# Start-up rework: first activation load issued early, padding rows filled by DMA, weight-transpose setup interleaved with the first token preparation, and gate/up matmuls reordered by chunk

A Trainium2 kernel in raw Bass, reviewed for correctness before it was run.

## The reference

~~~python
import numpy as np
import jax
import jax.numpy as jnp
def _softmax(x, axis=-1):
    return jax.nn.softmax(x, axis=axis)
def _gelu(x):
    return jax.nn.gelu(x, approximate=True)
def _silu(x):
    return jax.nn.silu(x)
def _sigmoid(x):
    return jax.nn.sigmoid(x)
def _layernorm(x, axis=-1, eps=1e-05):
    m = jnp.mean(x, axis=axis, keepdims=True)
    v = jnp.var(x, axis=axis, keepdims=True)
    return (x - m) / jnp.sqrt(v + eps)
def _scatter_add(tgt, idx, src, axis=0):
    return tgt.at[idx].add(src)
def _segment_sum(src, seg, n):
    return jax.ops.segment_sum(src, seg, n)
kernel_name = 'mk_prb_d1_jaxref_r8_21286a'
def setup_inputs(seed: int=0):
    np.random.seed(seed)
    _w = jnp.asarray
    def _L0_attn_setup():
        import jax, jax.numpy as jnp
        import numpy as np
        import math
        N_HEAD = 16
        N_EMBD = 128
        HEAD_DIM = N_EMBD // N_HEAD
        ROPE_BASE = 10000.0
        def _rope_cos_sin(T, dh, dtype):
            inv_freq = 1.0 / ROPE_BASE ** (jnp.arange(0, dh, 2, dtype=jnp.float32) / dh)
            freqs = jnp.arange(T, dtype=jnp.float32)[:, None] * inv_freq[None, :]
            cos = jnp.repeat(jnp.cos(freqs), 2, axis=-1).astype(dtype)
            sin = jnp.repeat(jnp.sin(freqs), 2, axis=-1).astype(dtype)
            return (cos, sin)
        def _apply_rope(x, cos, sin):
            x_even = x[..., ::2]
            x_odd = x[..., 1::2]
            x_rot = jnp.stack((-x_odd, x_even), axis=-1).reshape(x.shape)
            return x * cos + x_rot * sin
        key = jax.random.key(seed)
        k1, k2, k3 = jax.random.split(key, 3)
        B, T, C = (2, 256, N_EMBD)
        x = jax.random.normal(k1, (B, T, C), dtype=jnp.float32)
        Wqkv = jax.random.normal(k2, (C, 3 * C), dtype=jnp.float32) * (1.0 / math.sqrt(C))
        Wproj = jax.random.normal(k3, (C, C), dtype=jnp.float32) * (1.0 / math.sqrt(C))
        return {'x': x, 'Wqkv': Wqkv, 'Wproj': Wproj}
    _L0_attn_in = _L0_attn_setup()
    def _L0_ffn_setup():
        import jax, jax.numpy as jnp
        import numpy as np
        B, T, D = (2, 256, 128)
        DCD = 512
        RET = 128
        NEXP = 512
        NKEYS = 64
        H = 4
        KPH = 8
        key = jax.random.key(seed)
        ks = jax.random.split(key, 10)
        s = lambda k, shape, scale: jax.random.normal(k, shape, jnp.float32) * scale
        return {'hidden_states': jax.random.normal(ks[0], (B, T, D), jnp.float32), 'Wg': s(ks[1], (D, DCD), 0.02), 'bg': jnp.zeros((DCD,), jnp.float32), 'Wu': s(ks[2], (D, DCD), 0.02), 'bu': jnp.zeros((DCD,), jnp.float32), 'Wd': s(ks[3], (DCD, D), 0.02), 'bd': jnp.zeros((D,), jnp.float32), 'Wq': s(ks[4], (D, RET * H), 0.02), 'keys': s(ks[5], (H, NKEYS, 2, RET // 2), 0.02), 'down_embed': s(ks[6], (NEXP, D), 0.02), 'up_embed': s(ks[7], (NEXP, D), 0.02)}
    _L0_ffn_in = _L0_ffn_setup()
    _d = {'L0_attn_x': _L0_attn_in['x'], 'L0_attn_Wqkv': _L0_attn_in['Wqkv'], 'L0_attn_Wproj': _L0_attn_in['Wproj'], 'L0_ffn_Wg': _L0_ffn_in['Wg'], 'L0_ffn_bg': _L0_ffn_in['bg'], 'L0_ffn_Wu': _L0_ffn_in['Wu'], 'L0_ffn_bu': _L0_ffn_in['bu'], 'L0_ffn_Wd': _L0_ffn_in['Wd'], 'L0_ffn_bd': _L0_ffn_in['bd'], 'L0_ffn_Wq': _L0_ffn_in['Wq'], 'L0_ffn_keys': _L0_ffn_in['keys'], 'L0_ffn_down_embed': _L0_ffn_in['down_embed'], 'L0_ffn_up_embed': _L0_ffn_in['up_embed']}
    _x0 = _d['L0_attn_x']
    _d['L0_attn_x'] = jax.random.normal(jax.random.fold_in(jax.random.key(seed), 1), (4, 1024, 128), dtype=_x0.dtype)
    del _x0
    return _d
def reference(L0_attn_x, L0_attn_Wqkv, L0_attn_Wproj, L0_ffn_Wg, L0_ffn_bg, L0_ffn_Wu, L0_ffn_bu, L0_ffn_Wd, L0_ffn_bd, L0_ffn_Wq, L0_ffn_keys, L0_ffn_down_embed, L0_ffn_up_embed):
    def _L0_attn_ref(x, Wqkv, Wproj):
        import jax, jax.numpy as jnp
        import numpy as np
        import math
        N_HEAD = 16
        N_EMBD = 128
        HEAD_DIM = N_EMBD // N_HEAD
        ROPE_BASE = 10000.0
        def _rope_cos_sin(T, dh, dtype):
            inv_freq = 1.0 / ROPE_BASE ** (jnp.arange(0, dh, 2, dtype=jnp.float32) / dh)
            freqs = jnp.arange(T, dtype=jnp.float32)[:, None] * inv_freq[None, :]
            cos = jnp.repeat(jnp.cos(freqs), 2, axis=-1).astype(dtype)
            sin = jnp.repeat(jnp.sin(freqs), 2, axis=-1).astype(dtype)
            return (cos, sin)
        def _apply_rope(x, cos, sin):
            x_even = x[..., ::2]
            x_odd = x[..., 1::2]
            x_rot = jnp.stack((-x_odd, x_even), axis=-1).reshape(x.shape)
            return x * cos + x_rot * sin
        B, T, C = x.shape
        H, Dh = (N_HEAD, HEAD_DIM)
        qkv = x @ Wqkv
        q, k, v = jnp.split(qkv, 3, axis=-1)
        Q = q.reshape(B, T, H, Dh).transpose(0, 2, 1, 3)
        K = k.reshape(B, T, H, Dh).transpose(0, 2, 1, 3)
        V = v.reshape(B, T, H, Dh).transpose(0, 2, 1, 3)
        cos, sin = _rope_cos_sin(T, Dh, x.dtype)
        Q = _apply_rope(Q, cos, sin)
        K = _apply_rope(K, cos, sin)
        scores = jnp.einsum('bhqd,bhkd->bhqk', Q, K) / math.sqrt(Dh)
        causal = jnp.tril(jnp.ones((T, T), dtype=bool))
        scores = jnp.where(causal, scores, jnp.finfo(scores.dtype).min)
        attn = jax.nn.softmax(scores, axis=-1)
        y = jnp.einsum('bhqk,bhkd->bhqd', attn, V)
        y = y.transpose(0, 2, 1, 3).reshape(B, T, C)
        return y @ Wproj
    def _L0_ffn_ref(hidden_states, Wg, bg, Wu, bu, Wd, bd, Wq, keys, down_embed, up_embed):
        import jax, jax.numpy as jnp
        import numpy as np
        B, T, D = (2, 256, 128)
        DCD = 512
        RET = 128
        NEXP = 512
        NKEYS = 64
        H = 4
        KPH = 8
        b, t, d = hidden_states.shape
        q = (hidden_states @ Wq).reshape(b, t, 2, H, RET // 2)
        sim = jnp.einsum('btphn,hkpn->pbthk', q, keys)
        sc, ix = jax.lax.top_k(sim, KPH)
        sx, sy = (sc[0], sc[1])
        ixx, ixy = (ix[0], ix[1])
        all_sc = (sx[..., :, None] + sy[..., None, :]).reshape(b, t, H, KPH * KPH)
        all_ix = (ixx[..., :, None] * NKEYS + ixy[..., None, :]).reshape(b, t, H, KPH * KPH)
        scores, pk = jax.lax.top_k(all_sc, KPH)
        idx = jnp.take_along_axis(all_ix, pk, axis=-1)
        de = down_embed[idx]
        ue = up_embed[idx]
        w = jnp.einsum('btd,bthkd->bthk', hidden_states, de)
        w = jax.nn.silu(w) * jax.nn.softmax(scores, axis=-1)
        experts_states = jnp.einsum('bthk,bthkd->btd', w, ue)
        mlp = jax.nn.silu(hidden_states @ Wg + bg) * (hidden_states @ Wu + bu) @ Wd + bd
        return mlp + experts_states
    x = L0_attn_x
    xn = _layernorm(x, axis=-1)
    x = x + _L0_attn_ref(xn, L0_attn_Wqkv, L0_attn_Wproj) + _L0_ffn_ref(xn, L0_ffn_Wg, L0_ffn_bg, L0_ffn_Wu, L0_ffn_bu, L0_ffn_Wd, L0_ffn_bd, L0_ffn_Wq, L0_ffn_keys, L0_ffn_down_embed, L0_ffn_up_embed)
    return x
_drawn_inputs = setup_inputs
def setup_inputs(seed=0):
    import zlib
    import numpy as np
    out = dict(_drawn_inputs(seed))
    spreads = {'L0_ffn_bg': (0.0, 0.8), 'L0_ffn_bu': (0.0, 0.8), 'L0_ffn_bd': (0.0, 0.1)}
    factors = {'L0_ffn_Wg': 4.415,
     'L0_ffn_Wu': 4.352,
     'L0_ffn_Wd': 3.952,
     'L0_ffn_Wq': 8.0,
     'L0_ffn_keys': 8.0,
     'L0_ffn_down_embed': 7.042,
     'L0_ffn_up_embed': 7.631}
    for name, (base, spread) in spreads.items():
        noise = np.random.default_rng([zlib.crc32(name.encode()), seed]).standard_normal(out[name].shape)
        drawn = base * np.exp(spread * noise) if base else spread * noise
        out[name] = jnp.asarray(drawn.astype(out[name].dtype))
    for name, factor in factors.items():
        out[name] = (out[name] * factor).astype(out[name].dtype)
    return out
~~~

## The kernel before

This version passed the check below.

Parts that the change does not touch are left out, as marked.

~~~python
import numpy as np
import concourse.bass as bass
from concourse import mybir
from contextlib import ExitStack
F32 = mybir.dt.float32
BF16 = mybir.dt.bfloat16
ALU = mybir.AluOpType
ACT = mybir.ActivationFunctionType
AX = mybir.AxisListType
START = 1
B, T, D = 4, 1024, 128
H, DH = 16, 8
F = 512
NEXP, NKEYS, RH, KPH = 512, 64, 4, 8
HALF = D // 2
P = 128
NT = T // P
CHUNK = 512
NC = T // CHUNK
TPC = CHUNK // P
NF = F // P
PAIRS = H // 2
GROUPS = H // 4
XI = NEXP // NKEYS
TERMS = [(0, 0), (0, 1), (1, 0), (0, 2), (1, 1), (2, 0)]
KQ = len(TERMS) * DH
ROWS = P // 2
SCALE = float(DH) ** -0.5
MASKED = -1.0e30
EPS = 1e-5
NCAND = 20
# ... lines 32 to 41 left out
STAGES_A = 2 * NC
EXP_UNITS = []
# ... lines 44 to 47 left out
UNITS = len(EXP_UNITS)
PRODS = UNITS // 4
CHUNK1 = GROUPS * TPC * 4
STAGE_STARTS = [0, CHUNK1 // 2, CHUNK1, (CHUNK1 + UNITS) // 2]
NRING = 4
NSB = 2
# ... lines 54 to 57 left out
COPIERS = ("scalar", "vector")
COPIED_BY = {k: "scalar" for k in ("negmaxT", "sim", "down", "gate", "yT")}
COPIED_BY.update({k: "vector" for k in ("max", "xT", "qkv", "parts", "up", "experts", "y", "outT")})
SUMS = [("hidden", c, NF - 1) for c in range(NC)] + [("out", c, NF) for c in range(NC)]
NSUM = len(SUMS)
RETRIEVAL = [("sim", 0), ("top", 1.5), ("cand", 2.5), ("best", 3.5), ("dif", 4.3), ("weights", 5),
             ("zsum", 6.2), ("zinv", 7), ("keep", 9), ("inside", 14), ("clip", 15)]
STAGES = [kind for kind, _ in RETRIEVAL]
PREPARE = ("ln", "xn", "xT", "qkv", "split", "parts", "gate", "up")
EARLY = 14
PHASES = [("A", len(max_units(0)) + EARLY, 0.75), ("P", UNITS, 0.85), ("M", 2 * NC * NF, 1.35)]
MAX_BY = [0, 6, 46, 108]
RETRIEVE_AT = [("M", 9.5, 0), ("A", 5, 0), ("P", 4, 0), ("P", 24, 0), ("P", 46, 0), ("P", 68, 2), ("P", 90, 2),
               ("P", 112, 2)]
EXPERTS_AT = (43, 136)
PREP_AT, PREP_STEP = 92, 10
def build_slots():
# ... lines 75 to 81 left out
    total = now
    def put(phase, step, *tasks):
        slots.setdefault((phase, step), []).extend(tasks)
    def put_at(time, *tasks):
        time %= total
        _, phase, k = next((e for e in line if e[0] >= time), line[0])
# ... lines 88 to 125 left out
    put("P", CHUNK1 + 26, ("outT", 0))
    put("M", 3, ("yT", 1))
    put("M", 8, ("outT", 1))
    put("P", PREP_AT - 20, ("ln",))
    for c in range(NC):
        put("P", PREP_AT - 12 + 4 * c, ("xn", c))
        put("P", PREP_AT - 8 + 4 * c, ("xT", c))
    for n in range(NT + 1):
        at = PREP_AT + PREP_STEP * n
        if n >= 1:
            put("P", at - 2, ("split", n - 1))
        if n < NT:
            put("P", at, ("qkv", n))
        if n >= 1:
            put("P", at + 2, ("parts", n - 1))
    for k in range(NC * NF):
        slots.setdefault(("M", k), []).insert(0, ("gate", k // NF, k % NF))
        slots.setdefault(("M", NC * NF + k), []).insert(0, ("up", k // NF, k % NF))
    return slots
SLOTS = build_slots()
ALONE = [("ln",), ("xn", 0), ("xT", 0), ("xn", 1), ("xT", 1)]
for _n in range(NT + 1):
    if _n < NT:
        ALONE.append(("qkv", _n))
    if _n >= 1:
        ALONE += [("split", _n - 1), ("parts", _n - 1)]
def is_next(phase, t):
    return t[0] in PREPARE or phase == "M" and t[0] in STAGES
class Pass:
    def __init__(self, i, j, base=0, copy_base=None):
        self.i, self.j = i, j
        self.base = base
        self.copy_base = copy_base or {r: 0 for r in COPIERS}
# ... lines 159 to 170 left out
FIRST = Pass(None, 0)
FULL = Pass(0, 1)
# ... lines 173 to 176 left out
LAST = Pass(B - 1, None, *bases(B - 1))
class Steps:
    def __init__(self, engine, sem, per_pass):
        self.engine, self.sem, self.per, self.base, self.n, self.first = engine, sem, per_pass, 0, 0, 0
    def begin(self, p):
# ... lines 182 to 184 left out
        self.n = 0
    def mark(self, ins):
        ins.then_inc(self.sem, 1)
        self.n += 1
        return self.n
# ... lines 190 to 194 left out
def build(nc, x, wqkv, wproj, wg, bg, wu, bu, wd, bd, wq, keys, down, up, rope, out):
    ctx = ExitStack()
    with ctx:
        def sb(name, shape, dt=F32):
            return ctx.enter_context(nc.sbuf_tensor(name, shape, dt))
        def sem(name):
            return ctx.enter_context(nc.semaphore(name))
        parts_dram = nc.dram_tensor("parts_scratch", (2, 3, P, T), BF16, kind="Internal").ap()
        negmax_dram = nc.dram_tensor("negmax_scratch", (2, 2, 3, PAIRS // 2, T), BF16, kind="Internal").ap()
# ... lines 204 to 206 left out
        mask_kq = sb("mask_kq", [P, P], BF16)
        rope_sb = sb("rope_sb", [P, 2, NT, DH])
        wqkv_sb = sb("wqkv_sb", [P, 3 * D])
        wproj_sb = sb("wproj_sb", [P, D])
        wg_sb = sb("wg_sb", [P, F])
        wu_sb = sb("wu_sb", [P, F])
        wd_sb = sb("wd_sb", [P, NF, D])
        up_sb = sb("up_sb", [P, NF, D])
        downT = sb("downT", [P, NEXP])
        wsim = sb("wsim", [P, 2, RH, NKEYS])
        bg_sb = sb("bg_sb", [P, NF])
        bu_sb = sb("bu_sb", [P, NF])
        bd_sb = sb("bd_sb", [P, 1])
        half_neg = sb("half_neg", [P, NT])
        eps = sb("eps", [P, NT])
        zero_rows = sb("zero_rows", [3, 1, T], BF16)
        carrier = sb("carrier", [P, 1])
        NPT = 3
        pT = sb("pT", [P, NPT, 4, CHUNK])
        wq_sb = pT[:, 0, 0, :].rearrange("p (h a n) -> p h a n", h=RH, a=2)
        keys_sb = pT[0:NKEYS, 0, 1, :].rearrange("p (h a n) -> p h a n", h=RH, a=2)
        down_sb = pT[:, 0, 2, :].rearrange("p (t d) -> p t d", t=NF)
        wqT = sb("wqT", [P, P])
        keysT = sb("keysT", [P, NKEYS])
        xin = sb("xin", [P, NT, D])
        stats = sb("stats", [P, NT, 6])
        meanvar = sb("meanvar", [P, NT, 2])
        vareps = sb("vareps", [P, NT])
        rstd = sb("rstd", [P, NT])
        xn = sb("xn", [P, NT, D])
        xnT_next = sb("xnT_next", [P, T])
# ... lines 238 to 247 left out
        VW = (H - 1) * (DH + 1) + 32
# ... lines 249 to 270 left out
        ND = RH * (KPH + XI + NKEYS)
# ... lines 272 to 280 left out
        inside1 = sb("inside1", [P, 1])
        clipped = sb("clipped", [P, 1])
        coef = sb("coef", [P, TPC, NEXP])
        hidden_sum = sb("hidden_sum", [P, NC, CHUNK])
        oT = sb("oT", [P, CHUNK])
        xres = sb("xres", [P, TPC, D])
        osb = sb("osb", [P, TPC, D])
        sum_bank = ctx.enter_context(nc.psum_tensor("sum_bank", [P, CHUNK], F32))
        ring = ctx.enter_context(nc.psum_tensor("ring", [P, NRING, CHUNK], F32))
        sbank = ctx.enter_context(nc.psum_tensor("sbank", [P, NSB, CHUNK], F32))
        ybank = ctx.enter_context(nc.psum_tensor("ybank", [P, CHUNK], F32))
        ringb = [ring[:, k, :].bitcast(BF16) for k in range(NRING)]
        weights_loaded = sem("weights_loaded")
        consts_made = sem("consts_made")
        pool_setup = sem("pool_setup")
        setup_filled = sem("setup_filled")
        setup_copied = sem("setup_copied")
        x_loaded = sem("x_loaded")
        res_loaded = sem("res_loaded")
        stats_done = sem("stats_done")
        var_ready = sem("var_ready")
        rstd_ready = sem("rstd_ready")
        xn_ready = sem("xn_ready")
        ring_filled = sem("ring_filled")
        ring_copied_scalar = sem("ring_copied_scalar")
        ring_copied_vector = sem("ring_copied_vector")
        ring_copied = {"scalar": ring_copied_scalar, "vector": ring_copied_vector}
        sum_filled = sem("sum_filled")
        sum_read = sem("sum_read")
        qk_copied = sem("qk_copied")
        rot_ready = sem("rot_ready")
# ... lines 312 to 337 left out
        NLOAD = 15
        NCONST = 11
        NSTACK = (len(TERMS) * 2 + 1) * 2
        SETUP = [downT[:, t * P:(t + 1) * P] for t in range(NF)]
        for h in range(RH):
            SETUP += [wqT[:, :], keysT[:, :], wsim[:, 0, h, :], wsim[:, 1, h, :]]
        def filled(e, p, t):
            e.wait_ge(ring_filled, START + p.base + p.ring[t] + 1)
        def filled_before(e, p, t=None):
            e.wait_ge(ring_filled, START + p.base + (p.ring[t] + 1 if t else 0))
        def copied(e, p, t):
            e.wait_ge(ring_copied[COPIED_BY[t[0]]], START + p.copy_base[COPIED_BY[t[0]]] + p.nth[t])
        def bank_of(p, t):
            return ring[:, p.ring[t] % NRING, :]
        @block.sync
        def _(sp):
            for dst, src in [
                (wqkv_sb[:, :], wqkv), (wproj_sb[:, :], wproj), (wg_sb[:, :], wg), (wu_sb[:, :], wu),
                (wd_sb[:, :, :], wd.rearrange("(t p) c -> p t c", p=P)),
                (up_sb[:, :, :], up.rearrange("(t p) c -> p t c", p=P)),
                (down_sb[:, :, :], down.rearrange("(t p) c -> p t c", p=P)),
                (wq_sb[:, :, 0, :], wq[:, 0:RH * HALF].rearrange("d (h n) -> d h n", h=RH)),
                (wq_sb[:, :, 1, :], wq[:, RH * HALF:].rearrange("d (h n) -> d h n", h=RH)),
                (keys_sb[:, :, :, :], keys.rearrange("h k a n -> k h a n")),
                (bg_sb[:, :], bg.rearrange("(t p) -> p t", p=P)),
                (bu_sb[:, :], bu.rearrange("(t p) -> p t", p=P)),
                (bd_sb[:, :], bd.rearrange("(p a) -> p a", a=1)),
                (rope_sb[:, 0, :, :], rope[0].rearrange("(n p) d -> p n d", p=P)),
                (rope_sb[:, 1, :, :], rope[1].rearrange("(n p) d -> p n d", p=P)),
            ]:
                sp.dma_start(dst, src, allow_slow_non_contiguous=True).then_inc(weights_loaded, 16)
            for s in (x_loaded, res_loaded, parts_stored, parts_loaded, negmax_stored, negmax_loaded,
                      out_stored, xnT_moved, v_moved):
                sp.sem_inc(s, START)
            def load_rows(dst, batch, n0, n1, loaded):
                sp.dma_start(dst, batch[:, :, n0:n1, :].rearrange("b p n d -> (b p) n d")).then_inc(loaded, 16)
            def run(p, rows, next_rows, out_rows):
                i, j = p.i, p.j
                if j is not None:
                    sp.wait_ge(xn_ready, START + j * NT)
                    load_rows(xin[:, :, :], next_rows, 0, NT, x_loaded)
                if i is not None:
                    sp.wait_ge(ring_copied_vector, START + p.copy_base["vector"])
                    load_rows(xres[:, :, :], rows, 0, TPC, res_loaded)
                    for st in range(STAGES_A):
                        c, half = st // 2, st % 2
                        cols = slice(c * CHUNK, (c + 1) * CHUNK)
                        if st == STAGES_A - 1:
                            copied(sp, p, ("outT", 0))
                            sp.dma_start(out_rows[:, :, 0:TPC, :].rearrange("b p n d -> (b p) n d"), osb[:, :, :])\
                                .then_inc(out_stored, 16)
                            load_rows(xres[:, :, :], rows, TPC, NT, res_loaded)
                        copied(sp, p, ("negmaxT", st))
                        sp.dma_start(negmax_dram[half].rearrange("h s j t -> (h s j) t")[:, cols], negmaxT[:, :])\
                            .then_inc(negmax_stored, 16)
                        sp.wait_ge(negmax_stored, START + (i * STAGES_A + st + 1) * 16)
                        for hh in range(2):
                            r = HALF * hh + KQ
                            sp.dma_start(qs[r:r + 3, half * PAIRS // 2:(half + 1) * PAIRS // 2, cols],
                                         negmax_dram[half, hh][:, :, cols]).then_inc(negmax_loaded, 16)
                if j is not None:
                    filled(sp, p, ("qkv", NT - 1))
                    sp.dma_start(xnT[:, :], xnT_next[:, :]).then_inc(xnT_moved, 16)
                    copied(sp, p, ("parts", NT - 1))
                    for s in range(3):
                        for a in range(2):
                            sp.dma_start(parts_dram[a, s], partsT[:, a, s, :]).then_inc(parts_stored, 16)
                    sp.wait_ge(scores_filled, START + j * UNITS)
                    sp.dma_start(qs[KQ:KQ + 3, :, :], zero_rows[:, :, :].to_broadcast([3, PAIRS, T]))\
                        .then_inc(parts_loaded, 16)
                    sp.wait_ge(parts_stored, START + (j + 1) * (6 * 16))
                    for t, pair in enumerate(TERMS):
                        for a, dst in ((0, qs), (1, ks)):
                            for hh in range(2):
                                src = parts_dram[a, pair[a]].rearrange("(j h d) t -> h d j t", h=2, d=DH)[hh]
                                r = HALF * hh + DH * t
                                sp.dma_start(dst[r:r + DH, :, :], src).then_inc(parts_loaded, 16)
                    for hh in range(1, 2):
                        r = HALF * hh + KQ
                        sp.dma_start(qs[r:r + 3, :, :], zero_rows[:, :, :].to_broadcast([3, PAIRS, T])).then_inc(parts_loaded, 16)
                    sp.wait_ge(probs_used, START + j * PRODS)
                    sp.dma_start(vaug[:, :, :], vaug_next[:, :, :]).then_inc(v_moved, 16)
                if i is not None:
                    copied(sp, p, ("outT", 1))
                    sp.dma_start(out_rows[:, :, TPC:NT, :].rearrange("b p n d -> (b p) n d"), osb[:, :, :])\
                        .then_inc(out_stored, 16)
            run(FIRST, None, x_v[0:1], None)
            with sp.Fori(0, B - 1) as i:
                run(loop_pass(i), x_v[bass.ds(i, 1)], x_v[bass.ds(i + 1, 1)], o_v[bass.ds(i, 1)])
            run(LAST, x_v[B - 1:B], None, o_v[B - 1:B])
            sp.wait_ge(out_stored, START + B * NC * 16)
        @block.gpsimd
        def _(pool):
            g = nc.gpsimd
            for m in (ident, identb, mask_qk, mask_kq):
                g.memset(m[:, :], 0.0).then_inc(pool_setup, 1)
            pool.wait_ge(pool_setup, 4)
            for m in (ident, identb):
                g.affine_select(out=m[:, :], in_=m[:, :], pattern=[[-1, P]], compare_op=ALU.not_equal, fill=1.0,
                                base=0, channel_multiplier=1).then_inc(consts_made, 1)
            g.affine_select(out=mask_qk[:, :], in_=mask_qk[:, :], pattern=[[-1, P]], compare_op=ALU.is_ge,
                            fill=MASKED, base=0, channel_multiplier=1).then_inc(consts_made, 1)
            g.affine_select(out=mask_kq[:, :], in_=mask_kq[:, :], pattern=[[1, P]], compare_op=ALU.is_ge,
                            fill=MASKED, base=0, channel_multiplier=-1).then_inc(consts_made, 1)
            g.memset(half_neg[:, :], -0.5).then_inc(consts_made, 1)
            g.memset(eps[:, :], EPS).then_inc(consts_made, 1)
            g.memset(negmax_pad[:, :, :], 0.0).then_inc(consts_made, 1)
            g.memset(ks[:, :, :], 1.0).then_inc(consts_made, 1)
            g.memset(qs[:, :, :], 0.0).then_inc(consts_made, 1)
            g.memset(zero_rows[:, :, :], 0.0).then_inc(consts_made, 1)
            g.memset(vaug_next[:, :, :], 0.0).then_inc(pool_setup, 1)
            pool.wait_ge(pool_setup, 5)
            g.memset(vheads[:, :, :, DH:DH + 1], 1.0).then_inc(consts_made, 1)
            pool.wait_ge(weights_loaded, 16 * NLOAD)
            pool.wait_ge(consts_made, NCONST)
            for s in (var_ready, rstd_ready, rot_ready, pairs_ready, weighed, coef_ready, pool_steps):
                pool.sem_inc(s, START)
            steps = Steps(pool, pool_steps, 3 * NT)
            def task(p, phase, t):
                kind, n, b = t[0], t[-1] if len(t) == 2 else 0, p.batch(phase, t)
                if kind == "ln":
                    pool.wait_ge(stats_done, START + (b + 1) * NT)
                    pool.wait_ge(xn_ready, START + b * NT)
                    g.tensor_tensor(vareps[:, :], meanvar[:, :, 1], eps[:, :], ALU.add).then_inc(var_ready, 1)
                    pool.wait_ge(var_ready, START + b + 1)
                    g.tensor_tensor(rstd[:, :], vareps[:, :], half_neg[:, :], ALU.pow).then_inc(rstd_ready, 1)
                elif kind == "qkv":
                    pool.wait_ge(qk_copied, START + b * NT + n + 1)
                    pool.wait_ge(parts_ready, START + b * NT + max(n - 1, 0))
                    sin = rope_sb[:, 1, n:n + 1, :].rearrange("p o (e t) -> p o e t", t=2)
                    a2 = qk[:, n % 2, :, :].rearrange("p h (e t) -> p h e t", t=2)
# ... lines 469 to 473 left out
                elif kind == "sim":
                    copied(pool, p, ("sim", n))
                    pool.wait_ge(kept_ready, START + (b * NT + n) * RH)
                    for h in range(RH):
                        g.tensor_tensor(ssum[:, h, :, :],
# ... lines 479 to 481 left out
                elif kind == "zinv":
                    pool.wait_ge(zinv_ready, START + b * NT + n + 1)
                    k = steps.mark(g.tensor_tensor(
                        exz[:, :, :], edif[:, RH * KPH:RH * (KPH + XI)].rearrange("p (h i) -> p h i", h=RH),
# ... lines 486 to 493 left out
                elif kind == "clip":
                    pool.wait_ge(kept_ready, START + (b * NT + n + 1) * RH)
                    k = steps.mark(g.tensor_tensor(coef4[:, 0:2, :], coef4[:, 0:2, :], coef4[:, 2:4, :], ALU.add))
                    steps.need(k)
                    filled_before(pool, p, ("experts", n // TPC - 1, NF - 1) if n >= TPC else None)
                    c = n % TPC
                    pool.wait_ge(clipped_ready, START + b * NT + n + 1)
                    k = steps.mark(g.tensor_tensor(coef[:, c, :], coef4[:, 0, :], coef4[:, 1, :], ALU.add))
                    steps.need(k)
                    g.tensor_tensor(coef[:, c, NEXP - 1:NEXP], coef[:, c, NEXP - 1:NEXP], clipped[:, :], ALU.add)\
                        .then_inc(coef_ready, 1)
                    pool.wait_ge(coef_ready, START + b * NT + n + 1)
            def run(p):
                steps.begin(p)
                for phase, k, tasks in p.steps:
                    for t in tasks:
                        task(p, phase, t)
                steps.end(p)
            run(FIRST)
            with pool.Fori(0, B - 1) as i:
                run(loop_pass(i))
            run(LAST)
        @block.scalar
        def _(act):
            a = nc.scalar
            for n, dst in enumerate(SETUP):
                act.wait_ge(setup_filled, n + 1)
                a.activation(dst, sum_bank[:, 0:dst.shape[-1]], ACT.Copy).then_inc(setup_copied, 1)
            act.wait_ge(weights_loaded, 16 * NLOAD)
            act.wait_ge(consts_made, NCONST)
            for s in (yT4_ready, edif_ready, probs_ready, ring_copied_scalar, sum_read):
                act.sem_inc(s, START)
            def task(p, phase, t):
                kind, b = t[0], p.batch(phase, t)
                if t in p.ring and COPIED_BY[kind] == "scalar":
                    filled(act, p, t)
                    bank = bank_of(p, t)
                if kind == "negmaxT":
                    act.wait_ge(negmax_stored, START + (b * STAGES_A + t[1]) * 16)
                    a.activation(negmaxT[:, :], ringb[p.ring[t] % NRING][0:3 * H // 2, 0:CHUNK], ACT.Copy)\
                        .then_inc(ring_copied_scalar, 1)
                elif kind == "sim":
                    n = t[1]
                    act.wait_ge(dif_ready, START + b * NT + n)
                    act.wait_ge(pairs_ready, START + (b * NT + n) * RH)
                    a.activation(sim[:, :, :], bank.rearrange("p (g k) -> p g k", k=NKEYS), ACT.Copy)\
                        .then_inc(ring_copied_scalar, 1)
                elif kind == "weights":
                    n = t[1]
                    act.wait_ge(dif_ready, START + b * NT + n + 1)
                    act.wait_ge(weighed, START + (b * NT + n) * RH)
                    a.activation(edif[:, :], dif[:, :], ACT.Exp).then_inc(edif_ready, 1)
                elif kind == "ycopy":
                    k = t[1] * GROUPS + t[2]
                    act.wait_ge(probs_used, START + b * PRODS + last_product(t[1], t[2]) + 1)
                    filled_before(act, p, ("y", (k - 1) // GROUPS, (k - 1) % GROUPS) if k else None)
                    a.activation(yT4[:, :], ybank[:, :], ACT.Copy).then_inc(yT4_ready, 1)
                elif kind == "down":
                    a.activation(sexp[:, t[1], t[2], :], bank, ACT.Silu).then_inc(ring_copied_scalar, 1)
                elif kind == "gate":
                    _, c, f = t
                    if p.i is not None:
                        act.wait_ge(sum_filled, START + p.i * NSUM + SUMS.index(("out", c, NF)) + 1)
                    a.activation(sgate[:, c, f, :], bank, ACT.Silu, bias=bg_sb[:, f:f + 1])\
                        .then_inc(ring_copied_scalar, 1)
                elif kind == "yT":
                    a.activation(yT[:, :], bank, ACT.Copy).then_inc(ring_copied_scalar, 1)
                elif t in SUMS and kind == "hidden":
                    act.wait_ge(sum_filled, START + b * NSUM + SUMS.index(t) + 1)
                    a.activation(hidden_sum[:, t[1], :], sum_bank[:, :], ACT.Identity, bias=bd_sb[:, 0:1])\
                        .then_inc(sum_read, 1)
            def exponentials(p, n):
                prod, gr, kt, h, q0 = EXP_UNITS[n]
                act.wait_ge(scores_filled, START + p.i * UNITS + n + 1)
                act.wait_ge(probs_used, START + p.i * PRODS + max(prod + 1 - NPT, 0))
                a.activation(pT[:, prod % NPT, h % 4, q0:CHUNK], sbank[:, n % NSB, q0:CHUNK], ACT.Exp,
                             scale=SCALE).then_inc(probs_ready, 1)
            def run(p):
                for phase, k, tasks in p.steps:
# ... lines 573 to 581 left out
        def _(dve):
            v = nc.vector
            TOP_STEPS = 1 + 2 * RH + 4 + 2 + RH + 2
# ... lines 585 to 589 left out
            def choose(p, phase, t):
# ... lines 591 to 608 left out
                elif kind == "best":
                    dve.wait_ge(edif_ready, START + b * NT + n)
                    steps.need(steps.n)
                    o = RH * KPH
# ... lines 613 to 623 left out
                elif kind == "zsum":
                    dve.wait_ge(edif_ready, START + b * NT + n + 1)
                    steps.mark(v.tensor_reduce(zsum[:, :],
                                               edif[:, 0:RH * KPH].rearrange("p (h r) -> p h r", h=RH),
# ... lines 628 to 647 left out
            def prepare(p, b, t):
# ... lines 649 to 669 left out
                elif kind == "qkv":
# ... lines 671 to 675 left out
                    steps.mark(v.tensor_tensor(rot_a[:, n % 2, :, :],
                                               src[:, 0:2 * D].rearrange("p (h d) -> p h d", d=DH),
                                               rope_sb[:, 0, n:n + 1, :].to_broadcast([P, 2 * H, DH]), ALU.mult))
                    dve.wait_ge(v_moved, START + 16 * b)
                    v.tensor_copy(vheads[:, n, :, 0:DH], src[:, 2 * D:3 * D].rearrange("p (h d) -> p h d", d=DH))\
                        .then_inc(ring_copied_vector, 1)
# ... lines 682 to 699 left out
                elif kind == "parts":
                    dve.wait_ge(parts_stored, START + b * (6 * 16))
                    filled(dve, p, t)
                    v.tensor_copy(partsT[:, :, :, n * P:(n + 1) * P].rearrange("p a s t -> p (a s) t"),
                                  ringb[p.ring[t] % NRING][:, 0:6 * P].rearrange("p (a t) -> p a t", t=P))\
                        .then_inc(ring_copied_vector, 1)
            def task(p, phase, t):
# ... lines 707 to 729 left out
                elif kind == "outT":
                    c = t[1]
                    dve.wait_ge(res_loaded, START + 16 * (b * NC + c + 1))
                    dve.wait_ge(out_stored, START + 16 * (b * NC + c))
                    v.tensor_tensor(osb[:, :, :], bank.rearrange("p (n d) -> p n d", d=D), xres[:, :, :],
                                    ALU.add).then_inc(ring_copied_vector, 1)
                elif t in SUMS and kind == "out":
                    dve.wait_ge(sum_filled, START + b * NSUM + SUMS.index(t) + 1)
                    v.tensor_tensor(oT[:, :], sum_bank[:, :], hidden_sum[:, t[1], :], ALU.add).then_inc(sum_read, 1)
                elif kind == "up":
                    _, c, f = t
# ... lines 741 to 773 left out
            def run(p):
                steps.begin(p)
                for phase, k, tasks in p.steps:
                    for t in tasks:
                        task(p, phase, t)
                steps.end(p)
            run(FIRST)
            with dve.Fori(0, B - 1) as i:
                run(loop_pass(i))
            run(LAST)
        @block.tensor
        def _(pe):
            t_ = nc.tensor
            pe.wait_ge(weights_loaded, 16 * NLOAD)
            pe.wait_ge(consts_made, NCONST)
            n = 0
            def setup_done(ins):
                nonlocal n
                ins.then_inc(setup_filled, 1)
                n += 1
                pe.wait_ge(setup_copied, n)
            for t in range(NF):
                setup_done(t_.transpose(sum_bank[:, 0:P], down_sb[:, t, :], ident[:, :]))
            for h in range(RH):
                setup_done(t_.transpose(sum_bank[:, 0:P], wq_sb[:, h, :, :].rearrange("p a n -> p (a n)"), ident[:, :]))
                setup_done(t_.transpose(sum_bank[:, 0:NKEYS], keys_sb[:, h, :, :].rearrange("k a n -> k (a n)"), ident[0:NKEYS, 0:NKEYS]))
                for s in range(2):
                    r = slice(HALF * s, HALF * (s + 1))
                    setup_done(t_.matmul(sum_bank[:, 0:NKEYS], wqT[r, :], keysT[r, :], start=True, stop=True))
            for s in (ring_filled, sum_filled, scores_filled, probs_used):
                pe.sem_inc(s, START)
            def tokens(c):
                return slice(c * CHUNK, (c + 1) * CHUNK)
            def task(p, phase, t):
                kind, b = t[0], p.batch(phase, t)
                if kind in ("hidden", "out"):
                    c, e = t[1:]
                    last = next(u for u in SUMS if u[:2] == t[:2])
                    if e == 0:
                        pe.wait_ge(sum_read, START + b * NSUM + SUMS.index(last))
                    if t == ("hidden", 0, 0):
                        pe.wait_ge(ring_copied_vector, START + p.copy_base["vector"])
                    if kind == "hidden":
                        pair = (wd_sb[:, e, :], hT[:, c, e, :])
# ... lines 818 to 824 left out
                    if t == last:
                        ins.then_inc(sum_filled, 1)
                    return
                if t not in p.ring:
# ... lines 829 to 831 left out
                if p.ring[t] < NRING:
                    pe.wait_ge(ring_copied_scalar, START + p.copy_base["scalar"])
                    pe.wait_ge(ring_copied_vector, START + p.copy_base["vector"])
                else:
                    copied(pe, p, p.order[p.ring[t] - NRING])
# ... lines 837 to 840 left out
                if kind == "outT":
                    pe.wait_ge(sum_read, START + b * NSUM + SUMS.index(("out", t[1], NF)) + 1)
                if t == ("gate", 0, 0):
                    pe.wait_ge(xnT_moved, START + 16 * (b + 1))
                if t == ("max", 0, 0):
                    pe.wait_ge(parts_loaded, START + (b + 1) * (NSTACK * 16))
                if kind == "negmaxT":
                    pe.wait_ge(negmax_ready, START + b * STAGES_A + t[1] + 1)
                    for n in range(TPC):
                        ins = t_.transpose(bankb[:, n * P:(n + 1) * P], negmax_pad[:, n, :], identb[:, :])
# ... lines 851 to 857 left out
                elif kind == "y":
                    k = t[1] * GROUPS + t[2]
                    pe.wait_ge(yT4_ready, START + b * NC * GROUPS + k + 1)
                    for n in range(TPC):
                        ins = t_.transpose(bank[:, n * P:(n + 1) * P], yT4[:, n * P:(n + 1) * P], ident[:, :])
# ... lines 863 to 866 left out
                elif kind == "experts":
                    pe.wait_ge(coef_ready, START + b * NT + (t[1] + 1) * TPC)
                    for n in range(TPC):
                        ins = t_.transpose(bank[:, n * P:(n + 1) * P], coef[:, n, t[2] * P:(t[2] + 1) * P],
# ... lines 871 to 874 left out
                elif kind == "xT":
                    pe.wait_ge(xn_ready, START + b * NT + (n + 1) * TPC)
                    for m in range(TPC):
                        ins = t_.transpose(bank[:, m * P:(m + 1) * P], xn[:, n * TPC + m, :], ident[:, :])
# ... lines 879 to 881 left out
                elif kind == "parts":
                    pe.wait_ge(parts_ready, START + b * NT + n + 1)
                    for a in range(2):
                        for s in range(3):
# ... lines 886 to 891 left out
                elif kind == "max":
                    it, k0, w, heads = max_units(t[1])[n]
                    diag = k0 + w == P * (it + 1)
                    for s, h in enumerate(heads):
# ... lines 896 to 898 left out
                        if diag:
                            ins = t_.matmul(bank[:, (s + 1) * w - P:(s + 1) * w], identb[:, :], mask_qk[:, :],
                                            start=False, stop=True)
                ins.then_inc(ring_filled, 1)
            def scores(i, n):
                _, gr, kt, h, q0 = EXP_UNITS[n]
                c = chunk_of(n)
                if n in STAGE_STARTS:
                    pe.wait_ge(negmax_loaded, START + (i * STAGES_A + STAGE_STARTS.index(n) + 1) * 2 * 16)
                pe.wait_ge(probs_ready, START + i * UNITS + max(n - NSB + 1, 0))
                r = slice(HALF * (h % 2), HALF * (h % 2) + ROWS)
                diag = kt >= c * TPC
                ins = t_.matmul(sbank[:, n % NSB, q0:CHUNK], ks[r, h // 2, kt * P:(kt + 1) * P],
                                qs[r, h // 2, c * CHUNK + q0:(c + 1) * CHUNK], start=True, stop=not diag)
                if diag:
                    ins = t_.matmul(sbank[:, n % NSB, q0:q0 + P], identb[:, :], mask_kq[:, :], start=False, stop=True)
                ins.then_inc(scores_filled, 1)
            def values(i, m):
                _, gr, kt, _, q0 = EXP_UNITS[4 * m]
                c = chunk_of(4 * m)
                pe.wait_ge(probs_ready, START + i * UNITS + 4 * (m + 1))
                if m == 0:
                    pe.wait_ge(v_moved, START + 16 * (i + 1))
                if kt == 0:
                    pe.wait_ge(yT4_ready, START + i * NC * GROUPS + c * GROUPS + gr)
                last = kt == (c + 1) * TPC - 1
                for j in range(4):
                    v0 = (4 * gr + j) * (DH + 1)
                    ins = t_.matmul(ybank[32 * j:32 * j + 32, q0:CHUNK], vaug[:, kt, v0:v0 + 32],
                                    pT[:, m % NPT, j, q0:CHUNK], start=kt == 0, stop=last)
                ins.then_inc(probs_used, 1)
            def run(p):
                for phase, k, tasks in p.steps:
                    if phase == "P" and p.i is not None:
                        scores(p.i, k)
                        if k % 4 == 1 and k >= 5:
                            values(p.i, k // 4 - 1)
                    for t in tasks:
                        task(p, phase, t)
                    if phase == "P" and p.i is not None and k == UNITS - 1:
                        values(p.i, PRODS - 1)
            run(FIRST)
            with pe.Fori(0, B - 1) as i:
                run(loop_pass(i))
            run(LAST)
_INS = ['L0_attn_x', 'L0_attn_Wqkv', 'L0_attn_Wproj', 'L0_ffn_Wg', 'L0_ffn_bg', 'L0_ffn_Wu', 'L0_ffn_bu', 'L0_ffn_Wd',
        'L0_ffn_bd', 'L0_ffn_Wq', 'L0_ffn_keys', 'L0_ffn_down_embed', 'L0_ffn_up_embed']
def rope_table():
    inv = np.float32(1.0) / np.float32(10000.0) ** (np.arange(0, DH, 2, dtype=np.float32) / np.float32(DH))
    angle = np.arange(T, dtype=np.float32)[:, None] * inv[None, :].astype(np.float32)
    cos = np.repeat(np.cos(angle), 2, axis=-1)
    sin = np.repeat(np.sin(angle), 2, axis=-1) * np.tile(np.array([-1.0, 1.0], np.float32), DH // 2)
    return np.stack([cos, sin]).astype(np.float32)
def kernel(**inputs):
    import concourse.bacc as bacc
# ... lines 954 to 957 left out
    args = [nc.dram_tensor(n, a.shape, mybir.dt.from_np(a.dtype), kind="ExternalInput").ap()
            for n, a in arrays.items()]
    out = nc.dram_tensor("out_0", (B, T, D), F32, kind="ExternalOutput").ap()
# ... lines 961 to 963 left out
~~~

## The change

The change shortens the prologue. The first batch of `x` is fetched before the weights. The full Pool memsets of `qs`, `ks` and `vaug_next` shrink to the padding, with the `qs`/`ks` pad rows filled by broadcast DMA. The twenty setup transposes and matmuls through `sum_bank` are slotted between the first pass's ring tasks, so PE no longer idles on each ScalarE copy. In the M phase, gate and up now alternate per chunk.

~~~diff
--- before.py
+++ after.py
@@ -137,11 +137,10 @@
         if n < NT:
             put("P", at, ("qkv", n))
         if n >= 1:
             put("P", at + 2, ("parts", n - 1))
-    for k in range(NC * NF):
-        slots.setdefault(("M", k), []).insert(0, ("gate", k // NF, k % NF))
-        slots.setdefault(("M", NC * NF + k), []).insert(0, ("up", k // NF, k % NF))
+    for k, t in enumerate((kind, c, f) for c in range(NC) for kind in ("gate", "up") for f in range(NF)):
+        slots.setdefault(("M", k), []).insert(0, t)
     return slots
 SLOTS = build_slots()
 ALONE = [("ln",), ("xn", 0), ("xT", 0), ("xn", 1), ("xT", 1)]
 for _n in range(NT + 1):
@@ -218,9 +217,11 @@
         bu_sb = sb("bu_sb", [P, NF])
         bd_sb = sb("bd_sb", [P, 1])
         half_neg = sb("half_neg", [P, NT])
         eps = sb("eps", [P, NT])
-        zero_rows = sb("zero_rows", [3, 1, T], BF16)
+        NPAD = ROWS - KQ
+        pad_rows = sb("pad_rows", [NPAD, 2, T], BF16)
+        zero_rows = pad_rows[0:3, 0:1, :]
         carrier = sb("carrier", [P, 1])
         NPT = 3
         pT = sb("pT", [P, NPT, 4, CHUNK])
         wq_sb = pT[:, 0, 0, :].rearrange("p (h a n) -> p h a n", h=RH, a=2)
@@ -292,8 +293,9 @@
         ringb = [ring[:, k, :].bitcast(BF16) for k in range(NRING)]
         weights_loaded = sem("weights_loaded")
         consts_made = sem("consts_made")
         pool_setup = sem("pool_setup")
+        pads_stored = sem("pads_stored")
         setup_filled = sem("setup_filled")
         setup_copied = sem("setup_copied")
         x_loaded = sem("x_loaded")
         res_loaded = sem("res_loaded")
@@ -350,8 +352,12 @@
         def bank_of(p, t):
             return ring[:, p.ring[t] % NRING, :]
         @block.sync
         def _(sp):
+            for s in (x_loaded, res_loaded, parts_stored, parts_loaded, negmax_stored, negmax_loaded,
+                      out_stored, xnT_moved, v_moved):
+                sp.sem_inc(s, START)
+            sp.dma_start(xin[:, :, :], x_v[0]).then_inc(x_loaded, 16)
             for dst, src in [
                 (wqkv_sb[:, :], wqkv), (wproj_sb[:, :], wproj), (wg_sb[:, :], wg), (wu_sb[:, :], wu),
                 (wd_sb[:, :, :], wd.rearrange("(t p) c -> p t c", p=P)),
                 (up_sb[:, :, :], up.rearrange("(t p) c -> p t c", p=P)),
@@ -365,16 +371,20 @@
                 (rope_sb[:, 0, :, :], rope[0].rearrange("(n p) d -> p n d", p=P)),
                 (rope_sb[:, 1, :, :], rope[1].rearrange("(n p) d -> p n d", p=P)),
             ]:
                 sp.dma_start(dst, src, allow_slow_non_contiguous=True).then_inc(weights_loaded, 16)
-            for s in (x_loaded, res_loaded, parts_stored, parts_loaded, negmax_stored, negmax_loaded,
-                      out_stored, xnT_moved, v_moved):
-                sp.sem_inc(s, START)
+            sp.wait_ge(consts_made, NCONST)
+            for k, dst in ((0, qs), (1, ks)):
+                for hh in range(2):
+                    r = HALF * hh + KQ
+                    sp.dma_start(dst[r:r + NPAD, :, :], pad_rows[:, k:k + 1, :].to_broadcast([NPAD, PAIRS, T]))\
+                        .then_inc(pads_stored, 16)
+            sp.wait_ge(pads_stored, 16 * 4)
             def load_rows(dst, batch, n0, n1, loaded):
                 sp.dma_start(dst, batch[:, :, n0:n1, :].rearrange("b p n d -> (b p) n d")).then_inc(loaded, 16)
             def run(p, rows, next_rows, out_rows):
                 i, j = p.i, p.j
-                if j is not None:
+                if i is not None and j is not None:
                     sp.wait_ge(xn_ready, START + j * NT)
                     load_rows(xin[:, :, :], next_rows, 0, NT, x_loaded)
                 if i is not None:
                     sp.wait_ge(ring_copied_vector, START + p.copy_base["vector"])
@@ -441,13 +451,11 @@
                             fill=MASKED, base=0, channel_multiplier=-1).then_inc(consts_made, 1)
             g.memset(half_neg[:, :], -0.5).then_inc(consts_made, 1)
             g.memset(eps[:, :], EPS).then_inc(consts_made, 1)
             g.memset(negmax_pad[:, :, :], 0.0).then_inc(consts_made, 1)
-            g.memset(ks[:, :, :], 1.0).then_inc(consts_made, 1)
-            g.memset(qs[:, :, :], 0.0).then_inc(consts_made, 1)
-            g.memset(zero_rows[:, :, :], 0.0).then_inc(consts_made, 1)
-            g.memset(vaug_next[:, :, :], 0.0).then_inc(pool_setup, 1)
-            pool.wait_ge(pool_setup, 5)
+            for k in range(2):
+                g.memset(pad_rows[:, k, :], float(k)).then_inc(consts_made, 1)
+            g.memset(vaug_next[:, :, H * (DH + 1):VW], 0.0).then_inc(consts_made, 1)
             g.memset(vheads[:, :, :, DH:DH + 1], 1.0).then_inc(consts_made, 1)
             pool.wait_ge(weights_loaded, 16 * NLOAD)
             pool.wait_ge(consts_made, NCONST)
             for s in (var_ready, rstd_ready, rot_ready, pairs_ready, weighed, coef_ready, pool_steps):
@@ -515,15 +523,15 @@
             run(LAST)
         @block.scalar
         def _(act):
             a = nc.scalar
+            for s in (yT4_ready, edif_ready, probs_ready, ring_copied_scalar, sum_read):
+                act.sem_inc(s, START)
             for n, dst in enumerate(SETUP):
                 act.wait_ge(setup_filled, n + 1)
                 a.activation(dst, sum_bank[:, 0:dst.shape[-1]], ACT.Copy).then_inc(setup_copied, 1)
             act.wait_ge(weights_loaded, 16 * NLOAD)
             act.wait_ge(consts_made, NCONST)
-            for s in (yT4_ready, edif_ready, probs_ready, ring_copied_scalar, sum_read):
-                act.sem_inc(s, START)
             def task(p, phase, t):
                 kind, b = t[0], p.batch(phase, t)
                 if t in p.ring and COPIED_BY[kind] == "scalar":
                     filled(act, p, t)
@@ -785,22 +793,25 @@
         def _(pe):
             t_ = nc.tensor
             pe.wait_ge(weights_loaded, 16 * NLOAD)
             pe.wait_ge(consts_made, NCONST)
-            n = 0
-            def setup_done(ins):
-                nonlocal n
+            def setup_step(n):
+                if n > 0:
+                    pe.wait_ge(setup_copied, n)
+                if n < NF:
+                    ins = t_.transpose(sum_bank[:, 0:P], down_sb[:, n, :], ident[:, :])
+                else:
+                    h, k = (n - NF) // 4, (n - NF) % 4
+                    if k == 0:
+                        ins = t_.transpose(sum_bank[:, 0:P], wq_sb[:, h, :, :].rearrange("p a n -> p (a n)"),
+                                           ident[:, :])
+                    elif k == 1:
+                        ins = t_.transpose(sum_bank[:, 0:NKEYS], keys_sb[:, h, :, :].rearrange("k a n -> k (a n)"),
+                                           ident[0:NKEYS, 0:NKEYS])
+                    else:
+                        r = slice(HALF * (k - 2), HALF * (k - 1))
+                        ins = t_.matmul(sum_bank[:, 0:NKEYS], wqT[r, :], keysT[r, :], start=True, stop=True)
                 ins.then_inc(setup_filled, 1)
-                n += 1
-                pe.wait_ge(setup_copied, n)
-            for t in range(NF):
-                setup_done(t_.transpose(sum_bank[:, 0:P], down_sb[:, t, :], ident[:, :]))
-            for h in range(RH):
-                setup_done(t_.transpose(sum_bank[:, 0:P], wq_sb[:, h, :, :].rearrange("p a n -> p (a n)"), ident[:, :]))
-                setup_done(t_.transpose(sum_bank[:, 0:NKEYS], keys_sb[:, h, :, :].rearrange("k a n -> k (a n)"), ident[0:NKEYS, 0:NKEYS]))
-                for s in range(2):
-                    r = slice(HALF * s, HALF * (s + 1))
-                    setup_done(t_.matmul(sum_bank[:, 0:NKEYS], wqT[r, :], keysT[r, :], start=True, stop=True))
             for s in (ring_filled, sum_filled, scores_filled, probs_used):
                 pe.sem_inc(s, START)
             def tokens(c):
                 return slice(c * CHUNK, (c + 1) * CHUNK)
@@ -934,8 +945,14 @@
                         if k % 4 == 1 and k >= 5:
                             values(p.i, k // 4 - 1)
                     for t in tasks:
                         task(p, phase, t)
+                        if p is FIRST and phase == "P" and t in p.ring:
+                            setup_step(p.ring[t])
+                    if p is FIRST and phase == "P":
+                        for n in range(len([t for t in tasks if t in p.ring]), len(SETUP)):
+                            setup_step(n)
+                        pe.wait_ge(setup_copied, len(SETUP))
                     if phase == "P" and p.i is not None and k == UNITS - 1:
                         values(p.i, PRODS - 1)
             run(FIRST)
             with pe.Fori(0, B - 1) as i:
~~~

## The check

The check is the build for the chip, then a run in the instruction-level simulator with its race detector on. The run must end, and the outputs must be finite and agree with the reference within bounds. The ways it can end:

A. it passes
B. a data race: two accesses to the same memory (SBUF, PSUM or DRAM) that nothing orders, a PSUM bank conflict among them
C. a semaphore race: a wait that different increments can meet, or an increment or clear that is not ordered with a wait and can change what the wait sees
D. deadlock or hang: instructions wait on each other for ever, whether the build finds the cycle, the simulator stops, or the run times out
E. NaN or inf turns up in an output or on the way
F. wrong values: finite, but they differ from the reference by more than the check allows
G. a read of memory that was never written or still holds another tile's data, or an access out of bounds
H. the build refuses the kernel: no space, an operand or instruction that the hardware rules do not allow, or a check of the builder such as low-precision accumulation
I. the chip stops the program with an error

## The review, before the run

**Setup chain through `sum_bank`.** PE writes, ScalarE reads.
- `setup_step(n)` waits `setup_copied >= n`, then raises `setup_filled`. ScalarE copy n waits `setup_filled >= n + 1`. The chain stays strictly alternating.
- The index split matches `SETUP`: 4 `downT` steps, then `wqT`, `keysT`, `wsim 0`, `wsim 1` per head, 20 in all. `slice(HALF*(k-2), HALF*(k-1))` gives rows 0:64 and 64:128.
- `wqT` for head h+1 is overwritten only after a transpose that PE issues behind head h's matmuls.

**Count of interleaved steps.** `ALONE` holds 2 `xT`, 8 `qkv` and 8 `parts`, so 18 ring tasks with indices 0..17. Steps 18 and 19 come from the tail loop, followed by a wait for 20. This needs the whole of `ALONE` to be one P step of `FIRST`. The constructor is not shown, but the separate list and the `p.i is not None` guards fit that.

**Deadlock in the prologue.**
- The first four ring tasks wait `ring_copied_scalar >= START`. ScalarE now increments it before its setup loop; left behind that loop it would have closed a cycle.
- The ring tasks in `ALONE` are copied by VectorE, so ScalarE owes nothing but setup copies.
- SP's new `consts_made` wait depends on Pool, which needs only `pool_setup >= 4` first.

**Early START on ScalarE semaphores.** No consumer may treat it as "setup finished". PE waits `setup_copied` 20 before M, where `wsim` is first read, and before any later `downT` or `sum_bank` use. `wq_sb`, `keys_sb` and `down_sb` live in `pT` slot 0. Exponentials overwrite that slot only after `scores_filled` in the loop.

**Padding of `qs` and `ks`.**
- `KQ` = 48 and `NPAD` = 16, so pads cover rows 48..63 and 112..127. The `TERMS` loads cover 0..47 and 64..111. All 128 rows are written.
- `qs` gets 0 and `ks` gets 1, as before.
- The memsets precede the DMAs through `consts_made`. SP waits for all 64 increments before it issues the `zero_rows` and `parts_loaded` DMAs that gate `("max", 0, 0)`. The full count means the data landed, as the Trainium skill's "DMA: Bandwidth & Descriptors" states.
- `zero_rows` remains a [3, 1, T] view of zeros.

**`vaug_next`.** Heads fill columns 0..143: eight values and a one each. The memset covers 144..166, and `VW` = 15*9 + 32 = 167. Ones and pad are disjoint, so dropping the wait is sound. Interleaved disjoint writes already pass, as with the two `wq_sb` DMAs.

**Counts.** `consts_made`: 4 selects, 3 memsets, 2 pad memsets, pad columns and ones make 11 = `NCONST`. `NSTACK` is untouched at 26. `x_loaded` still gets START plus 16 per batch, and `FIRST` no longer reloads. Loop pass i waits `xn_ready` for batch i before overwriting `xin`.

**Gate/up order.** M still has 16 slots. gate(0) and up(1) do not move. gate(1) moves later, from 4..7 to 8..11, which eases its wait on `("out", 1, NF)`. Only up(0) moves earlier, to 4..7.
- gate(0,f) sits at least four ring positions ahead of up(0,f). With `("yT", 1)` between them, PE's reuse waits up to and including that of up(0,f) cover the copy of gate(0,f). The gate value is therefore ready even without an explicit wait in the hidden VectorE lines.
- Bank indices and copy numbers appear to come from the task order (`p.ring`, `p.nth`), so they follow it.
- `("hidden", 0, 0)` still waits for all vector copies of the previous pass.

**Numerics and shapes.** The arithmetic is the same. `x_v[0]` has the [P, NT, D] layout of `xin`.

**Space.** `pad_rows` takes 4 KiB per partition against 2 KiB. Several tiles are not visible, so this cannot be closed by a full sum.

**Least trust:** the PE interleave's reliance on a single P step in `FIRST`, followed by the 2 KiB of extra SBUF.

Chances: A 85%, B 3%, C 1%, D 4%, E 1%, F 1%, G 2%, H 3%, I 0%.

Forecast: A.

## The result

The version passed the check.

## An earlier try

An earlier version of this change deadlocked:

~~~text
DeadlockException: Deadlock detected!
simulate(): machine quiescent with 29 timeline(s) still parked — deadlock:
  core 0 I-3077: parked on SemWait { wait: SyncWait { sync_type: semaphore, id: 106, ant_name: Some("x_loaded"), wait_mode: sem_ge_imm, wait_value: Some(17), wait_reg: None }, receive_overhead_ns: 7 }
  core 0 I-3078: parked on DeviceAcquire { device: Engine { engine: DVE, component: WAIT_STAGE }, role: OTHER, parts: DeviceParts { mask: 65535, mode: 0 } }
  core 0 I-3079: parked on DeviceAcquire { device: Engine { engine: DVE, component: WAIT_STAGE }, role: OTHER, parts: DeviceParts { mask: 65535, mode: 0 } }
  core 0 I-3080: parked on DeviceAcquire { device: Engine { engine: DVE, component: WAIT_STAGE }, role: OTHER, parts: DeviceParts { mask: 65535, mode: 0 } }
  core 0 I-3081: parked on DeviceAcquire { device: Engine { engine: DVE, component: WAIT_STAGE }, role: OTHER, parts: DeviceParts { mask: 65535, mode: 0 } }
  core 0 I-3082: parked on DeviceAcquire { device: Engine { engine: DVE, component: WAIT_STAGE }, role: OTHER, parts: DeviceParts { mask: 65535, mode: 0 } }
[cut]
~~~

From that version to this one:

~~~diff
--- before.py
+++ after.py
@@ -347,18 +347,21 @@
             e.wait_ge(ring_filled, START + p.base + p.ring[t] + 1)
         def filled_before(e, p, t=None):
             e.wait_ge(ring_filled, START + p.base + (p.ring[t] + 1 if t else 0))
         def copied(e, p, t):
             e.wait_ge(ring_copied[COPIED_BY[t[0]]], START + p.copy_base[COPIED_BY[t[0]]] + p.nth[t])
         def bank_of(p, t):
             return ring[:, p.ring[t] % NRING, :]
         @block.sync
         def _(sp):
+            for s in (x_loaded, res_loaded, parts_stored, parts_loaded, negmax_stored, negmax_loaded,
+                      out_stored, xnT_moved, v_moved):
+                sp.sem_inc(s, START)
             sp.dma_start(xin[:, :, :], x_v[0]).then_inc(x_loaded, 16)
             for dst, src in [
                 (wqkv_sb[:, :], wqkv), (wproj_sb[:, :], wproj), (wg_sb[:, :], wg), (wu_sb[:, :], wu),
                 (wd_sb[:, :, :], wd.rearrange("(t p) c -> p t c", p=P)),
                 (up_sb[:, :, :], up.rearrange("(t p) c -> p t c", p=P)),
                 (down_sb[:, :, :], down.rearrange("(t p) c -> p t c", p=P)),
                 (wq_sb[:, :, 0, :], wq[:, 0:RH * HALF].rearrange("d (h n) -> d h n", h=RH)),
                 (wq_sb[:, :, 1, :], wq[:, RH * HALF:].rearrange("d (h n) -> d h n", h=RH)),
                 (keys_sb[:, :, :, :], keys.rearrange("h k a n -> k h a n")),
@@ -370,21 +373,18 @@
             ]:
                 sp.dma_start(dst, src, allow_slow_non_contiguous=True).then_inc(weights_loaded, 16)
             sp.wait_ge(consts_made, NCONST)
             for k, dst in ((0, qs), (1, ks)):
                 for hh in range(2):
                     r = HALF * hh + KQ
                     sp.dma_start(dst[r:r + NPAD, :, :], pad_rows[:, k:k + 1, :].to_broadcast([NPAD, PAIRS, T]))\
                         .then_inc(pads_stored, 16)
             sp.wait_ge(pads_stored, 16 * 4)
-            for s in (res_loaded, parts_stored, parts_loaded, negmax_stored, negmax_loaded,
-                      out_stored, xnT_moved, v_moved):
-                sp.sem_inc(s, START)
             def load_rows(dst, batch, n0, n1, loaded):
                 sp.dma_start(dst, batch[:, :, n0:n1, :].rearrange("b p n d -> (b p) n d")).then_inc(loaded, 16)
             def run(p, rows, next_rows, out_rows):
                 i, j = p.i, p.j
                 if i is not None and j is not None:
                     sp.wait_ge(xn_ready, START + j * NT)
                     load_rows(xin[:, :, :], next_rows, 0, NT, x_loaded)
                 if i is not None:
                     sp.wait_ge(ring_copied_vector, START + p.copy_base["vector"])
@@ -518,25 +518,25 @@
                         task(p, phase, t)
                 steps.end(p)
             run(FIRST)
             with pool.Fori(0, B - 1) as i:
                 run(loop_pass(i))
             run(LAST)
         @block.scalar
         def _(act):
             a = nc.scalar
+            for s in (yT4_ready, edif_ready, probs_ready, ring_copied_scalar, sum_read):
+                act.sem_inc(s, START)
             for n, dst in enumerate(SETUP):
                 act.wait_ge(setup_filled, n + 1)
                 a.activation(dst, sum_bank[:, 0:dst.shape[-1]], ACT.Copy).then_inc(setup_copied, 1)
             act.wait_ge(weights_loaded, 16 * NLOAD)
             act.wait_ge(consts_made, NCONST)
-            for s in (yT4_ready, edif_ready, probs_ready, ring_copied_scalar, sum_read):
-                act.sem_inc(s, START)
             def task(p, phase, t):
                 kind, b = t[0], p.batch(phase, t)
                 if t in p.ring and COPIED_BY[kind] == "scalar":
                     filled(act, p, t)
                     bank = bank_of(p, t)
                 if kind == "negmaxT":
                     act.wait_ge(negmax_stored, START + (b * STAGES_A + t[1]) * 16)
                     a.activation(negmaxT[:, :], ringb[p.ring[t] % NRING][0:3 * H // 2, 0:CHUNK], ACT.Copy)\
                         .then_inc(ring_copied_scalar, 1)
~~~

## Which parts matter

Each of these was run through the same check:

- the change without its part at lines 354 to 371 (from `for dst, src in [`) of the kernel before: deadlocked ("DeadlockException: Deadlock detected! / simulate(): machine quiescent with 39 timeline(s) still parked — deadlock: /   core 0 I-3071: parked on SemWait { wait: SyncWait { sync_type: semaphore, id: 106, ant_name: Some("x_loaded"), wait_mode: sem_ge_imm, wait_value: Some(17), wait_reg: None }, receive_overhead_ns: 7 }")
- the change without its part at lines 376 to 449 (from `if j is not None:`) of the kernel before: read memory that it had not written, or went out of bounds ("RuntimeError: Attempt to read data for sbuf tensor pad_rows (id: 24) accessed memory that's partially uninitialized")
- the change without its part at lines 789 to 938 (from `n = 0`) of the kernel before: passed the check

## Why

The version holds because each start-up step that was moved took its increments and its initialisation along.

**`x_loaded`.** VectorE's first wait for rows needs 17, that is `START` + 16.
- SP now opens with `sp.sem_inc(s, START)` over a list that includes `x_loaded`, then issues `sp.dma_start(xin[:, :, :], x_v[0]).then_inc(x_loaded, 16)`. `FIRST` no longer loads, because of `if i is not None and j is not None:`.
- The earlier try had the DMA but dropped `x_loaded` from the list, so the count stopped at 16. The waiter is VectorE in `FIRST`. The next increment comes later in SP's code, in `load_rows` of the first loop pass, behind `sp.wait_ge(xn_ready, START + j * NT)`. That wait needs the rows VectorE had not yet processed. The tool names this wait: "x_loaded" with `wait_value: Some(17)`.
- Without the part at lines 354 to 371, `FIRST` still skips the load and nothing replaces it. The same wait is reported.

**ScalarE's `START`.**
- In `FIRST`, PE waits `ring_copied_scalar >= START` before the first ring task, and `setup_step(0)` comes after that task. ScalarE's setup loop waits `setup_filled >= 1`. The increment now stands ahead of the loop.
- Left behind the loop, ScalarE would wait for step 0 while PE, before step 0, waited for ScalarE. The earlier try had this order too, but its first named wait is `x_loaded` and both were fixed together. This cycle alone was not run.
- All 18 ring tasks in `ALONE` are copied by VectorE. Had `xT` been copied by ScalarE, its copy would stand behind all 20 setup copies, while PE needs it no later than ring index 4, with at most steps 0 to 3 issued. Not run.

**`sum_bank`.**
- `pe.wait_ge(setup_copied, n)` precedes setup write n, and `act.wait_ge(setup_filled, n + 1)` precedes its copy, so the two engines alternate.
- Steps 0 to 17 follow the ring tasks. The tail loop does 18 and 19, and `pe.wait_ge(setup_copied, len(SETUP))` closes the phase before `wsim` and `downT` are read.
- Without the part at lines 789 to 938 the kernel also passed. The interleaving is therefore not needed for right results, and the early ScalarE `START` does no harm without it.

**Pad rows.**
- `KQ` = 48 and `NPAD` = 16, so rows 48..63 and 112..127 come from the broadcasts, and 0..47 and 64..111 from the `TERMS` loads. No row of `qs` or `ks` stays unwritten.
- Pool fills `pad_rows` before `consts_made` reaches `NCONST`, still 11. SP waits for that, then for `pads_stored` at 64, before the loads that release `("max", 0, 0)`.
- Without the part at lines 376 to 449, the old memset fills only the `zero_rows` view, [3, 1, T] of `pad_rows`. The broadcast then reads "partially uninitialized" bytes, as the tool says.

**`vaug_next`.** The heads cover columns 0..143 and the memset 144..166, with `VW` = 167. A lower bound that is too high would leave columns unwritten; one that is too low would overlap the ones, and no wait separates the two memsets any longer. Not run.

**Gate and up.** Only up of chunk 0 moves earlier, to M steps 4..7, behind gate of chunk 0 at 0..3. The VectorE lines that read `sgate` are left out, so the printed code does not show every wait behind this order; the pass covers it.

**Not settled.** The gate/up reorder and the ScalarE move were never run apart from the rest. Nothing shown measures the start-up time.

## On a chip

The Trainium skill's "DMA: Bandwidth & Descriptors" says a DMA semaphore must be 0 at first DMA use and be waited on in multiples of 16. `x_loaded` here holds `START` before its first DMA and is waited on at 17; the kernel before used the same scheme, and no run shown tests it on a chip. Whether start-up becomes shorter there is also open.

## The review in hindsight

The forecast was right. Two steps decided it. The first was the count "`x_loaded` still gets START plus 16 per batch, and `FIRST` no longer reloads", which is what the earlier try and the run without lines 354 to 371 got wrong. The second was the ScalarE step, "left behind that loop it would have closed a cycle"; that follows from the code, though no run isolates it. The pad-row reasoning also named the ordering through `consts_made` whose other end, the memsets of `pad_rows`, the second run shows to be needed.

One real flaw: in the gate/up argument, `("yT", 1)` is placed between gate and up of chunk 0 without saying for which passes. By `is_next`, `yT` is not a next-batch task, so `FIRST` should not have it. There, if nothing else comes between, up(0,f) reuses the bank of gate(0,f) directly. The conclusion is the same, but that pass was not worked out.

The place of least trust was the PE interleave. The run without it passes too, and the interleave passes as written. The parts that failed when left out were the one with the early load and the pad broadcasts, and the one with the memsets of `pad_rows` and the skipped load in `FIRST`.

## What to carry to other kernels

When a load or an initial increment moves to start-up, recount its semaphore from zero: the initial offset, each DMA, and the first wait's value. When setup work is interleaved with main work on one engine, check that no increment the main work needs ahead of a setup step stands, on the other engine, behind that engine's wait for the same or a later step. When a whole-tensor memset is replaced by a fill of the padding, check that the fill's source is written in full and that the remaining writes cover every other row.
